# A change to a kernel

A Trainium2 kernel in raw Bass. Each change is traced through the code before it is run; then its result is given, and at the end why.

## The inputs

From the reference program:

~~~python
kernel_name = 'mk_decoder_preln_d2_seqx_r4_5f9f77'
~~~

The reference program's inputs, by name, type and shape:

~~~text
x: float32 [8, 112, 512]
ctx_2048: float32 [8, 375, 512]
mask_BxS2_ik0: int32 [8, 375]
mask_BxS2_bk0: bool [8, 375]
L0_attn_wq: float32 [512, 512]
L0_attn_bq: float32 [512]
L0_attn_wk: float32 [512, 512]
L0_attn_bk: float32 [512]
L0_attn_wv: float32 [512, 512]
L0_attn_bv: float32 [512]
L0_attn_wo: float32 [512, 512]
L0_attn_bo: float32 [512]
L0_xattn_Wq: float32 [512, 512]
L0_xattn_bq: float32 [512]
L0_xattn_Wk: float32 [512, 512]
L0_xattn_bk: float32 [512]
L0_xattn_Wv: float32 [512, 512]
L0_xattn_bv: float32 [512]
L0_xattn_Wo: float32 [512, 512]
L0_xattn_bo: float32 [512]
L0_xattn_ln_gamma: float32 [512]
L0_xattn_ln_beta: float32 [512]
L0_xattn_residual_scale: float32 []
L0_ffn_ln1_w: float32 [512]
L0_ffn_ln2_w: float32 [512]
L0_ffn_Wq: float32 [512, 4096]
L0_ffn_Wk: float32 [512, 512]
L0_ffn_Wv: float32 [512, 512]
L0_ffn_Wo: float32 [4096, 512]
L0_ffn_Wr: float32 [512, 32]
L0_ffn_expert_bias: float32 [32]
L0_ffn_Wg: float32 [32, 512, 256]
L0_ffn_Wu: float32 [32, 512, 256]
L0_ffn_Wd: float32 [32, 256, 512]
L0_ffn_Wsg: float32 [512, 256]
L0_ffn_Wsu: float32 [512, 256]
L0_ffn_Wsd: float32 [256, 512]
L1_attn_Wq: float32 [512, 512]
L1_attn_Wk: float32 [512, 512]
L1_attn_Wv: float32 [512, 512]
L1_attn_Wo: float32 [512, 512]
L1_attn_learnable_bias: float32 [32, 256]
L1_attn_softmax_offset: float32 [32]
L1_xattn_norm_w: float32 [512]
L1_xattn_wq: float32 [512, 512]
L1_xattn_wk: float32 [512, 512]
L1_xattn_wv: float32 [512, 512]
L1_xattn_wo: float32 [512, 512]
L1_xattn_wg: float32 [512, 512]
L1_ffn_w_gate: float32 [2048, 512]
L1_ffn_w_up: float32 [2048, 512]
L1_ffn_w_down: float32 [512, 2048]
~~~

## The kernel

This version passes the check below. Parts that the changes do not touch are left out, as marked.

~~~python
from collections import namedtuple
from contextlib import ExitStack, contextmanager
import numpy as np
import concourse.bass as bass
from concourse import mybir
F32 = mybir.dt.float32
F32R = mybir.dt.float32r
BF16 = mybir.dt.bfloat16
I32 = mybir.dt.int32
U8 = mybir.dt.uint8
ALU = mybir.AluOpType
ACT = mybir.ActivationFunctionType
AX_X = mybir.AxisListType.X
P = 128
B, S, D = 8, 112, 512
KC = D // P
T = B * S
NH = 2
HB = B // NH
HT = T // NH
# ... lines 21 to 26 left out
E_MOE, TOPK, EI = 32, 8, 256
NC = EI // P
NP_ = 3
HP = P // 2
# ... lines 31 to 34 left out
NR = 4
# ... lines 36 to 43 left out
HR = D + E_MOE
EW = 2 * KC * EI + NC * D
FFN = 2048
NG = 4
GQ = 8
# ... lines 49 to 70 left out
NROW = _at
# ... lines 72 to 81 left out
class Early:
# ... lines 83 to 91 left out
    def split_high(self, act, loaded, hi_done):
        act.wait_ge(loaded, 16 * len(self.raws))
        for raw, hi in zip(self.raws, self.his):
            act.activation(hi, raw, ACT.Copy).then_inc(hi_done, 1)
# ... lines 96 to 102 left out
class Norm:
    def __init__(self, nc, g, name, src, kind, eps2=0.0, w=None, keep=None, rows=None, ready=0, loads=(),
                 arrived=None):
        self.loads, self.arrived = loads, arrived
# ... lines 107 to 113 stand in the diff
        self.ahead, self.first = (), None
        (self.stats_done, self.aggr_done, self.var_done, self.rstd_done, self.h_done, self.ssq_done, self.ms_done,
         self.rrms_done, self.y_done, self.tr_done, self.hi_done, self.lo_done, self.early_in, self.early_hi,
         self.early_lo) = map(sem, ("stats", "aggr", "var", "rstd", "h", "ssq", "ms", "rrms", "y", "tr", "hi", "lo",
                                    "early_in", "early_hi", "early_lo"))
    def begin(self, ctx, early, ahead=(), first=None):
        ctx.enter_context(self.stack)
        self.early, self.ahead, self.first = early, ahead, first
# ... lines 122 to 127 left out
    def moments(self, dve, b):
        dve.wait_ge(self.stats_done, b + 1)
        dve.bn_aggr(self.mv[:, b, :], self.g.stats[:, b, :]).then_inc(self.aggr_done, 1)
        dve.wait_ge(self.aggr_done, b + 1)
        dve.tensor_scalar(self.var[:, b:b + 1], self.mv[:, b, 1:2], 1e-5, None, ALU.add).then_inc(self.var_done, 1)
    def roots(self, pool, b):
        power, one = self.g.const("power")[0:S, 0:1], slice(b, b + 1)
        rstd, ssq, ms, rrms = (t[:, one] for t in (self.rstd, self.ssq, self.ms, self.rrms))
        pool.wait_ge(self.var_done, b + 1)
        pool.tensor_tensor(rstd, self.var[:, one], power, ALU.pow).then_inc(self.rstd_done, 1)
        if self.kind == "ln_rms":
            pool.wait_ge(self.rstd_done, b + 1)
            pool.tensor_tensor(ssq, rstd, rstd, ALU.mult).then_inc(self.ssq_done, 1)
            pool.wait_ge(self.ssq_done, 2 * b + 1)
            pool.tensor_tensor(ssq, ssq, self.mv[:, b, 1:2], ALU.mult).then_inc(self.ssq_done, 1)
            pool.wait_ge(self.ssq_done, 2 * b + 2)
            pool.tensor_scalar(ms, ssq, self.eps2, None, ALU.add).then_inc(self.ms_done, 1)
            pool.wait_ge(self.ms_done, b + 1)
            pool.tensor_tensor(rrms, ms, power, ALU.pow).then_inc(self.rrms_done, 1)
    def rows(self, dve, b):
        dve.wait_ge(self.rstd_done, b + 1)
        dve.tensor_scalar(self.h[:, b, :], self.src[:, b, :], self.mv[:, b, 0:1], self.rstd[:, b:b + 1],
                          ALU.subtract, ALU.mult).then_inc(self.h_done, 1)
        if self.kind == "ln_rms":
            dve.wait_ge(self.rrms_done, b + 1)
            dve.wait_ge(self.h_done, b + 1)
            dve.scalar_tensor_tensor(self.y[:, b, :], self.h[:, b, :], self.rrms[:, b:b + 1], self.w,
                                     ALU.mult, ALU.mult).then_inc(self.y_done, 1)
# ... lines 156 to 201 left out
    def gpsimd(self, pool):
# ... lines 203 to 209 left out
        pool.tensor_tensor(self.rstd[:, :], self.var[:, :], self.g.const("power")[0:S, :], ALU.pow).then_inc(self.rstd_done, 1)
        self.early.split_low(pool, self.early_hi, self.early_lo)
    def scalar(self, act):
        g = self.g
        def transposed_high(b):
            act.wait_ge(self.tr_done, b + 1)
            act.activation(g.hT_hi[:, :, b * S:(b + 1) * S], g.bank[b][:, 0:KC * S].rearrange("p (k s) -> p k s", k=KC),
                           ACT.Copy).then_inc(self.hi_done, 1)
        if self.arrived:
            pieces = len(self.early.raws)
            act.wait_ge(self.arrived, 16 * pieces)
            for b in range(B):
                if b < pieces:
                    act.activation(self.early.his[b], self.early.raws[b], ACT.Copy).then_inc(self.early_hi, 1)
# ... lines 224 to 227 left out
        self.early.split_high(act, self.early_in, self.early_hi)
        for b in range(2, B):
            transposed_high(b)
    def transposes(self, pe, at, to):
        g, ready = self.g, self.h_done if self.kind == "ln" else self.y_done
        if self.first and at == 0:
            pe.wait_ge(self.first.consts_in, 16)
        for b in range(at, to):
            pe.wait_ge(ready, b + 1)
            for k in range(KC):
                t = pe.transpose(g.bank[b][:, k * S:(k + 1) * S], self.y[:, b, k * P:(k + 1) * P],
                                 g.const("ident")[0:S, 0:S])
            t.then_inc(self.tr_done, 1)
def mm3(pe, out, w_hi, w_lo, x_hi, x_lo, first, last):
    pe.matmul(out, w_hi, x_hi, start=first, stop=False)
# ... lines 243 to 249 stand in the diff
        sem = ctx.enter_context(semaphores(nc, name))
        raw, w_hi, w_lo = weights
        if also:
# ... lines 253 to 255 left out
        if early:
            early_in, early_hi, early_lo = map(sem, ("early_in", "early_hi", "early_lo"))
        raw_in = [sem("raw_in0"), sem("raw_in1")]
        hi_done, lo_done, mm_done, out_done = map(sem, ("hi", "lo", "mm", "out"))
# ... lines 260 to 287 left out
        def _(sp):
# ... lines 289 to 296 left out
            if spill:
                sp.dma_start(spill[1], spill[0]).then_inc(spill[2], 16)
# ... lines 299 to 315 left out
        def _(act):
            def split_high(i, u):
                act.wait_ge(raw_in[u], 16 * i)
                act.activation(w_hi[:, u, :], raw[:, u, :], ACT.Copy).then_inc(hi_done, 1)
            def also_part(i):
                return also_raw[:, bass.ds(i * AW, AW)] if also_arrived else also_raw[:, :]
            def body(i, last):
                if value and last:
                    act.wait_ge(v_in, 16)
                    act.activation(v_hi[:, :, :], v_raw[:, :, :], ACT.Copy).then_inc(v_hi_done, 1)
                for u in range(2):
# ... lines 327 to 329 left out
                    for t in range(NH if rope and not near else 0):
                        r = 2 * u + t
                        act.wait_ge(mm_done, done_by(i, r))
                        act.wait_ge(out_done, 4 * i + r + 1)
                        act.activation(turned[0:64, r, :], g.bank[r][64:P, 0:HT], ACT.Copy).then_inc(swap_done, 1)
                        act.activation(turned[64:P, r, :], g.bank[r][0:64, 0:HT], ACT.Copy).then_inc(swap_done, 1)
                if also:
# ... lines 337 to 340 left out
                    act.activation(also_all_hi[:, bass.ds(i * AW, AW)], also_part(i), ACT.Copy).then_inc(also_hi, 1)
# ... lines 342 to 344 left out
            if early and not early.reuses:
                early.split_high(act, early.arrived or early_in, early_hi)
            if early and early.reuses:
                act.wait_ge(mm_done, 2 * M)
                early.split_high(act, early_in, early_hi)
            if parts:
                act.wait_ge(spill[2], 16)
# ... lines 352 to 357 stand in the diff
                    act.activation(v_out[:, b, :], g.bank[4 + b % 4][0:S, :], ACT.Sigmoid).then_inc(v_done, 1)
        @block.gpsimd
        def _(pool):
            norm.gpsimd(pool)
            pool.sem_inc(lo_done, 2)
            if value and hd == 16:
# ... lines 364 to 368 left out
            def body(i, last):
                if value and last:
# ... lines 371 to 391 left out
        def _(dve):
            norm.vector(dve)
            dve.sem_inc(out_done, 4)
            if needs:
                dve.wait_ge(needs, 16)
            def body(i, last):
                for u in range(2):
                    for t in range(NH):
# ... lines 400 to 409 left out
                        elif bias is not None:
                            dve.tensor_scalar(dst, g.bank[r][:, 0:HT], bias[:, 2 * i + u:2 * i + u + 1] if isinstance(i, int) else
                                              bias[:, bass.ds(2 * i + u, 1)], scale or 1.0,
                                              ALU.add, ALU.mult).then_inc(out_done, 1)
                        else:
                            dve.tensor_scalar(dst, g.bank[r][:, 0:HT], scale or 1.0, None,
                                              ALU.mult).then_inc(out_done, 1)
                    if rope:
                        for t in range(NH):
# ... lines 419 to 421 left out
                            dve.tensor_tensor(out[:, 2 * i + u, t * HT:(t + 1) * HT], cosd[:, r, :], turned[:, r, :],
                                              ALU.add).then_inc(out_done, 1)
# ... lines 424 to 428 left out
            if value:
                for b in range(B if heads is not None else 0):
                    dve.wait_ge(v_mm, b + 1)
                    src = g.bank[4 + b % 4][0:S, :]
                    if parts:
                        dve.wait_ge(part_done, b + 1)
                        dve.tensor_tensor(parts[1](b), src, parts[0](b).bitcast(F32), ALU.subtract).then_inc(v_done, 1)
# ... lines 436 to 445 left out
        def _(pe):
# ... lines 447 to 454 left out
            for t in range(NH):
                pe.wait_ge(norm.lo_done, HB * (t + 1))
                for u in range(2):
                    pe.wait_ge(norm.early_lo, u + 1)
                    unit(0, u, t)
                    if t == 0 and u == 0:
                        norm.transposes(pe, norm.front, B)
            with pe.Fori(1, M // 2) as i:
                for u in range(2):
                    pe.wait_ge(lo_done, 2 * i + u + 1)
                    for t in range(NH):
                        pe.wait_ge(out_done, 4 * i + 2 * u + t + 1)
                        unit(i, u, t)
            if value:
                pe.wait_ge(v_lo_done, 1)
                for b in range(B):
                    if b >= 4:
                        pe.wait_ge(v_done, b - 3)
                    for k in range(KC):
                        x = mm3(pe, g.bank[4 + b % 4][0:S, :], g.hT_hi[:, k, b * S:(b + 1) * S],
# ... lines 475 to 481 stand in the diff
    NK = S + 1 if sink is not None else S
    with ExitStack() as ctx:
        def sb(n, shape, dt=F32):
            return ctx.enter_context(nc.sbuf_tensor(f"{name}_{n}", shape, dt))
# ... lines 486 to 490 left out
        pT = sb("pT", [NK, 4, 4, S])
        r_few = sb("r_few", [P, S])
# ... lines 493 to 499 stand in the diff
        ps_s, ps_t, ps_o, ps_y = g.bank[0:4], g.bank[4:6], g.bank[6], g.bank[7]
        (wo_in, q_done, s_done, sr_done, top_done, sub_done, exp_done, t_done, pT_done, pv_done, few_done, rT_mm,
         r_done, oT_done, y_done, add_done, bo_done, sink_set) = map(sem, (
# ... lines 503 to 505 left out
        assert nc.sbuf_base <= (GATE_AT if sink is not None else ROWS_AT) - PAIR
        block = ctx.enter_context(nc.Block())
        def head_rows(j):
            return slice(HD * j, HD * (j + 1))
        def rounds(n):
            if SG == 1:
# ... lines 512 to 519 left out
        def _(pool):
# ... lines 521 to 527 left out
            if sink is not None:
                pool.tensor_copy(s_rows[:, :, :, :, S], sink.rearrange("p (g j h) -> p g j h", g=2, j=4)).then_inc(sink_set, 1)
            for n in range(N):
                if n >= SG + 2 and (n - 2) % SG == 0:
                    following.roots(pool, (n - 2) // SG - 1)
                for j in range(4):
                    if sink is not None and n == 0 and j == 0:
# ... lines 535 to 538 left out
            for b in range((N - 3) // SG, B - 1):
                following.roots(pool, b)
        @block.scalar
        def _(act):
            def take_q(b):
# ... lines 544 to 550 stand in the diff
                act.activation(p_rows[:, n % 2, j], p_rows[:, n % 2, j], ACT.Exp).then_inc(exp_done, 1)
            def turned(n, j):
                act.wait_ge(t_done, 4 * n + j + 1)
                if n:
                    act.wait_ge(pv_done, n)
                act.activation(pT[:, j], ps_t[j % 2][0:NK, 0:4 * S].rearrange("p (h s) -> p h s", h=4), ACT.Copy
                               ).then_inc(pT_done, 1)
            def inverses(b):
                act.wait_ge(rT_mm, b + 1)
                if b:
                    act.wait_ge(oT_done, b)
# ... lines 562 to 568 stand in the diff
            for n in range(N):
                for j in range(4):
                    turned(n, j)
                if n + 1 < N:
                    for j in range(4):
# ... lines 574 to 581 stand in the diff
                dve.wait_ge(s_done, n + 1)
                if n >= 2:
                    dve.wait_ge(sub_done, 4 * (n - 2) + j + 1)
                dve.scalar_tensor_tensor(s_rows[:, n % 2, j, :, 0:S],
                                         ps_s[j][0:S, 0:4 * S].rearrange("p (h s) -> p h s", h=4), scale,
                                         bias(n % SG, j), ALU.mult, ALU.add).then_inc(sr_done, 1)
                dve.wait_ge(sr_done, 4 * n + j + 1)
                dve.tensor_reduce(top[:, n % 2, j, :], s_rows[:, n % 2, j], AX_X, ALU.max).then_inc(top_done, 1)
            def few_inverses(b):
                dve.wait_ge(pv_done, SG * (b + 1))
                if b:
                    dve.wait_ge(rT_mm, b)
                dve.reciprocal(r_few[:, :], ps_y[:, 0:S]).then_inc(few_done, 1)
            def heads_out(b):
                dve.wait_ge(pv_done, SG * (b + 1))
                dve.wait_ge(r_done, b + 1)
# ... lines 598 to 601 left out
            def add(b):
# ... lines 603 to 605 left out
                dve.tensor_tensor(x[:, b, :], ps_y[0:S, :], x[:, b, :], ALU.add).then_inc(add_done, 1)
# ... lines 607 to 611 left out
            if bias_in:
                dve.wait_ge(bias_in, 16)
# ... lines 614 to 618 left out
            for n in range(N):
# ... lines 620 to 628 left out
                if ends:
                    if b:
                        following.rows(dve, b - 1)
# ... lines 632 to 634 left out
        def _(pe):
            def scores(n):
                b = n // SG
# ... lines 638 to 648 stand in the diff
                pe.wait_ge(exp_done, 4 * n + j + 1)
                if 4 * n + j >= 2:
                    pe.wait_ge(pT_done, 4 * n + j - 1)
                for r in range(4):
                    t = pe.transpose(ps_t[j % 2][0:NK, r * S:(r + 1) * S], p_rows[:, n % 2, j, r, :],
                                     g.const("ident")[0:S, 0:S])
                t.then_inc(t_done, 1)
            def values(n):
                b = n // SG
                pe.wait_ge(pT_done, 4 * n + 4)
                if n % SG == 0 and b:
                    pe.wait_ge(oT_done, b)
                for r, (c, i) in enumerate(rounds(n)):
                    for j in range(4):
                        at = HD * ((4 * c + j) * SG + i)
# ... lines 664 to 700 left out
def cross_attention(nc, g, name, x, qT, ctx_dram, context, w_hi, w_lo, wo_dram, kind, k_bias=None, v_bias=None,
# ... lines 702 to 704 left out
    clip = kind == "clip"
    with ExitStack() as ctx:
        def sb(n, shape, dt=F32):
            return ctx.enter_context(nc.sbuf_tensor(f"{name}_{n}", shape, dt))
# ... lines 709 to 715 left out
        r_T = sb("r_T", [P, KC, S])
# ... lines 717 to 721 left out
        if clip:
            s_clip = sb("s_clip", [CW, 4, CK, S])
            p_sum = sb("p_sum", [CW, 2, 4, S])
            part_sum, p_sum_done, ones_done = map(sem, ("part_sum", "p_sum", "ones"))
# ... lines 726 to 730 left out
            clip_done, beta_done, st_done, mv_done, var_done, rstd_done, sc_done = map(
                sem, ("clip", "beta", "st", "mv", "var", "rstd", "sc"))
# ... lines 733 to 741 left out
        ps_s, ps_kv, ps_o, ps_y = g.bank[0:4], g.bank[4:6], g.bank[6], g.bank[7]
        assert nc.sbuf_base <= (ROWS_AT if clip else GATE_AT - 4 * EW)
        block = ctx.enter_context(nc.Block())
        def by_head(ap):
            return ap.rearrange("p (c s) -> p c s", s=S)
# ... lines 747 to 755 left out
        def _(pool):
# ... lines 757 to 760 left out
            def root(b):
                pool.wait_ge(var_done, b + 1)
                pool.tensor_tensor(rstd[:, :], var[:, :], g.const("power")[0:S, 0:1], ALU.pow).then_inc(rstd_done, 1)
            def chunk_sum(b, c):
# ... lines 765 to 767 left out
                if n >= 2:
                    pool.wait_ge(ones_done, n - 1)
# ... lines 770 to 775 left out
            for b in range(B):
                if clip:
# ... lines 778 to 785 left out
                    pool.tensor_tensor(x[:, b, :], x[:, b, :], norm.beta, ALU.add).then_inc(beta_done, 1)
                    if b:
                        following.roots(pool, b - 1)
# ... lines 789 to 798 stand in the diff
                pool.tensor_copy(r_wide[:, :, :], r_den[:, :].unsqueeze(2).broadcast_to([S, H, HD])
                                 ).then_inc(wide_done, 1)
        @block.scalar
        def _(act):
            def split_high(b):
# ... lines 804 to 806 left out
                act.activation(c_hi[b % 2][:, :, :], c_raw[:, :, :], ACT.Copy).then_inc(c_hi_done, 1)
            def exponent(b, h):
                n = H * b + h
                if clip:
# ... lines 811 to 826 left out
        def _(dve):
# ... lines 828 to 857 left out
            def turned(b, h):
# ... lines 859 to 862 left out
                dve.tensor_copy(pT[:, h // 4 % 2, h % 4], by_head(ps_s[h % 4][0:CW, 0:CK * S])).then_inc(pT_done, 1)
            def inverse(b):
                dve.wait_ge(exp_done, H * (b + 1))
                if b:
                    dve.wait_ge(wide_done, b)
                dve.reciprocal(r_den[:, :], den[:, b % 2, :]).then_inc(rd_done, 1)
# ... lines 869 to 881 stand in the diff
                dve.tensor_tensor(oT[:, :, :], by_head(ps_o[:, 0:KC * S]), r_T[:, :, :], ALU.mult).then_inc(oT_done, 1)
            def rows_of(b):
                dve.wait_ge(y_done, b + 1)
                if clip:
                    dve.scalar_tensor_tensor(y_rows[:, :], ps_y[0:S, :], norm.rs, norm.bo_rs,
                                             ALU.mult, ALU.add).then_inc(rows_done, 1)
                else:
                    dve.tensor_tensor(y_rows[:, :], ps_y[0:S, :], gate[:, b, :], ALU.mult).then_inc(rows_done, 1)
            def add(b):
                dve.wait_ge(rows_done, b + 1)
                if clip:
# ... lines 893 to 901 left out
            def finish(b):
                if clip:
                    dve.wait_ge(sc_done, b + 1)
                    dve.wait_ge(rstd_done, b + 1)
                    dve.wait_ge(beta_done, b + 1)
                    dve.scalar_tensor_tensor(x[:, b, :], scaled[:, :], rstd[:, 0:1], x[:, b, :], ALU.mult, ALU.add
# ... lines 908 to 915 stand in the diff
                for j in range(4):
                    clip_scores(b, j)
                keys_values(b + 1, 0)
                keys_values(b + 1, 1)
                if b:
                    rows_of(b - 1)
# ... lines 922 to 939 stand in the diff
                    inverse(b - 1)
                for h in range(4):
# ... lines 942 to 951 left out
                    top(b, h)
                if b:
# ... lines 954 to 961 stand in the diff
                turned(b, 6)
                turned(b, 7)
                keys_values(b + 1, 2)
# ... lines 965 to 970 stand in the diff
                    keys_values(b + 1, 2 * c)
            for m in range(UN):
                keys_values(0, m)
            for b in range(B):
                if clip:
                    clip_batch(b)
                else:
                    max_batch(b)
# ... lines 979 to 985 stand in the diff
        @block.tensor
        def _(pe):
# ... lines 988 to 1008 left out
            def head_rows(j):
                return slice(HD * j, HD * (j + 1))
# ... lines 1011 to 1040 left out
            def values(b, c):
# ... lines 1042 to 1045 left out
                if clip:
# ... lines 1047 to 1050 left out
                for kc in range(CK):
                    for j in range(4):
                        o = pe.matmul(ps_o[head_rows(j), at], v[:, b % 2, kc, HD * (4 * c + j):HD * (4 * c + j + 1)],
                                      pT[:, c % 2, j, kc, :], start=(kc == 0), stop=(kc == CK - 1))
                o.then_inc(pv_done, 1)
# ... lines 1056 to 1062 stand in the diff
                                  start=True, stop=True)
                d.then_inc(ones_done, 1)
            def spread(b):
                pe.wait_ge(wide_done, b + 1)
                if b:
                    pe.wait_ge(rows_done, b)
                for c in range(KC):
                    r = pe.matmul(ps_y[:, c * S:(c + 1) * S], r_wide[:, 4 * c:4 * c + 4, :], g.const("ident")[0:S, 0:S],
                                  start=True, stop=True)
                r.then_inc(rT_mm, 1)
            def out_rows(b):
                pe.wait_ge(oT_done, b + 1)
                for k in range(KC):
                    y = pe.matmul(ps_y[0:S, :], oT[:, k, :], wo[:, k, :], start=(k == 0), stop=(k == KC - 1))
# ... lines 1077 to 1130 left out
def group_attention(nc, g, name, x2, q, kT, v_parts, weights, wq_dram, wo_dram, rope, causal, refill):
# ... lines 1132 to 1136 left out
    scale = float(P) ** -0.5
    with ExitStack() as ctx:
        def sb(n, shape, dt=F32):
            return ctx.enter_context(nc.sbuf_tensor(f"{name}_{n}", shape, dt))
# ... lines 1141 to 1154 left out
        ps_st, ps_q, ps_o, ps_y = g.bank[0:2], g.bank[2:4], g.bank[4:6], g.bank[6:8]
        raw_in = [sem("raw_in0"), sem("raw_in1")]
        (wh_done, wl_done, qm_done, swap_done, sin_done, cos_done, q_done) = map(sem, (
# ... lines 1158 to 1197 left out
        def _(pool):
# ... lines 1199 to 1214 left out
            def probabilities(n, u):
                pool.wait_ge(r_done, 2 * n + u + 1)
# ... lines 1217 to 1239 left out
        def _(act):
            def split_high(i):
# ... lines 1242 to 1245 left out
                act.activation(w_hi[:, i % 2, :], raw[:, i % 2, :], ACT.Copy).then_inc(wh_done, 1)
            def swap(i):
# ... lines 1248 to 1250 left out
                if i >= 2:
                    act.wait_ge(q_done, i - 1)
                act.activation(turned[0:64, i % 2, :], ps_q[i % 2][64:P, 0:HT], ACT.Copy).then_inc(swap_done, 1)
                act.activation(turned[64:P, i % 2, :], ps_q[i % 2][0:64, 0:HT], ACT.Copy).then_inc(swap_done, 1)
            def output_weights(grp):
                for p in range(4):
# ... lines 1257 to 1261 left out
                    act.activation(wo_hi[:, piece(p)], wo_raw[:, piece(p)], ACT.Copy).then_inc(woh_done, 1)
# ... lines 1263 to 1265 left out
            def turned_rows(n, u):
# ... lines 1267 to 1269 left out
                act.activation(pT_hi[:, u], heads(ps_st[u][0:S]), ACT.Copy).then_inc(ph_done, 1)
            def heads_high(n, u):
# ... lines 1272 to 1274 left out
                act.activation(oT_hi[:, u], heads(ps_o[u]), ACT.Copy).then_inc(oh_done, 1)
# ... lines 1276 to 1297 left out
        def _(dve):
            def cosine(i):
# ... lines 1300 to 1303 left out
                if grp:
                    dve.wait_ge(s_done, 2 * (B * (grp - 1) + HB * (t + 1)))
                dve.tensor_tensor(tokens(q[:, m, t * HT:(t + 1) * HT]), tokens(ps_q[i % 2][:, 0:HT]), table(rope[0]),
                                  ALU.mult).then_inc(cos_done, 1)
            def put_q(i):
# ... lines 1309 to 1311 left out
                now = q[:, m, t * HT:(t + 1) * HT]
                dve.wait_ge(sin_done, i + 1)
                dve.wait_ge(cos_done, i + 1)
                dve.tensor_tensor(now, now, turned[:, i % 2, :], ALU.add).then_inc(q_done, 1)
# ... lines 1316 to 1332 left out
            def denominator(n, u):
# ... lines 1334 to 1336 left out
                dve.reciprocal(r_den[:, u, :], den[:, u, :]).then_inc(r_done, 1)
            def add(n):
# ... lines 1339 to 1342 left out
                dve.tensor_tensor(x2[:, b, :], ps_y[n % 2][0:S, :], x2[:, b, :], ALU.add).then_inc(add_done, 1)
# ... lines 1344 to 1381 left out
        def _(pe):
            def query(i):
# ... lines 1384 to 1389 left out
                for k in range(KC):
                    at = slice(k * P, (k + 1) * P)
                    now = slice(t * HT, (t + 1) * HT)
# ... lines 1393 to 1395 left out
            def scores(n):
                grp, b = divmod(n, B)
                now = slice(b * S, (b + 1) * S)
                pe.wait_ge(q_done, UG * grp + (GQ if b < HB else UG))
# ... lines 1400 to 1451 left out
def moe(nc, g, name, x, x_back, x2, w, wr_dram, bias, consts_dram, w_dram, rows_dram, sums_dram):
    with ExitStack() as ctx:
        def sb(n, shape, dt=F32):
            return ctx.enter_context(nc.sbuf_tensor(f"{name}_{n}", shape, dt))
# ... lines 1456 to 1481 left out
        before = sb("before", [S, S], BF16)
# ... lines 1483 to 1490 left out
        row = sb("row", [S, B, TOPK])
# ... lines 1492 to 1513 left out
        rows = [sb(f"slot_rows{i}", [P, HR]) for i in range(NR - 1)]
# ... lines 1515 to 1532 left out
        halves = (slice(0, HP), slice(HP, P))
# ... lines 1534 to 1637 left out
        def _(act):
# ... lines 1639 to 1664 left out
            def weigh_blocks(b):
                act.wait_ge(ob_done, b + 1)
                act.activation(one_blk[:, b % 4], one_blk[:, b % 4].bitcast(F32), ACT.Copy,
                               scale=mconst("token")[0:S, b:b + 1]).then_inc(or_done, 1)
# ... lines 1669 to 1777 left out
                dve.tensor_scalar(over[:, :], mconst("halves")[0:E_MOE], nb[:, 0:1], None, ALU.is_lt).then_inc(nb_step, 1)
# ... lines 1779 to 1846 left out
            dve.tensor_copy(before[:, :], mconst("before")[0:S]).then_inc(c16_done, 1)
# ... lines 1848 to 1936 left out
        def _(pe):
# ... lines 1938 to 2015 left out
            for b in range(B):
                if b % HB == 0:
                    pe.wait_ge(scT_done, b // HB + 1)
# ... lines 2019 to 2095 left out
def experts(nc, g, norm, name, w_dram, E, acc, weights, shares_dram=None):
    U = NH * NC
    DT = NH * KC
    with ExitStack() as ctx:
        def sb(n, shape, dt=F32):
            return ctx.enter_context(nc.sbuf_tensor(f"{name}_{n}", shape, dt))
# ... lines 2102 to 2162 left out
        def _(act):
            def split_high(e, slot, i):
                if i == 0:
                    act.wait_ge(raw_in, 16 * e)
                act.activation(w_hi[:, slot, i * PW:(i + 1) * PW], raw[:, i * PW:(i + 1) * PW], ACT.Copy).then_inc(hi_done, 1)
            def body(e, slot, first, last):
                for n in range(U):
# ... lines 2170 to 2176 left out
                    act.activation(a_hi[:, t, c, :], prod[:, c, :], ACT.Copy).then_inc(ah_done, 1)
# ... lines 2178 to 2215 left out
        def _(pe):
# ... lines 2217 to 2236 left out
            def body(e, slot, first, last):
                if first:
                    pe.wait_ge(norm.early_lo, 2)
                    pe.wait_ge(norm.lo_done, HB)
# ... lines 2241 to 2257 left out
def add_back(nc, g, name, x, acc, out=None):
    with semaphores(nc, name) as sem, nc.Block() as block:
# ... lines 2260 to 2276 left out
        if out is not None:
            @block.sync
            def _(sp):
                for i in range(2):
                    sp.wait_ge(x_done, HB * (i + 1))
# ... lines 2282 to 2285 left out
def transposed(nc, g, name):
    with nc.sbuf_tensor(f"{name}_hT_hi", [P, KC, T], F32R) as hi, nc.sbuf_tensor(f"{name}_hT_lo", [P, KC, T], F32R) as lo:
# ... lines 2288 to 2295 left out
def program(nc, a, out):
    with ExitStack() as ctx:
        def sb(n, shape, dt=F32):
            return ctx.enter_context(nc.sbuf_tensor(n, shape, dt))
        g = Shared()
        g.bank = [ctx.enter_context(nc.psum_tensor(f"bank{i}", [P, 512], F32)) for i in range(8)]
        consts = sb("consts", [P, NCONST])
        rows = sb("late_rows", [P, NROW - NROW0])
# ... lines 2304 to 2306 left out
        g.const = lambda n: consts[:, CONSTS[n][0]:CONSTS[n][0] + CONSTS[n][1]]
        def row(n):
            at, width = ROWS[n]
            return rows0[:, at:at + width] if at < NROW0 else rows[:, at - NROW0:at - NROW0 + width]
        g.row = row
# ... lines 2312 to 2324 left out
        ready = nc.alloc_semaphore("ready")
        x_spilled = nc.dram_tensor("x_spilled", (S, B, D), F32).ap()
        x_out, x_back = nc.alloc_semaphore("x_out"), nc.alloc_semaphore("x_back")
        x_kv_in, x_ctx_in, y_kv_in, y_ctx_in, b_bias_in, y_mask_in = (
            nc.alloc_semaphore(n) for n in ("x_kv_in", "x_ctx_in", "y_kv_in", "y_ctx_in", "b_bias_in", "y_mask_in"))
# ... lines 2330 to 2334 left out
        pvec_in, consts_in = nc.alloc_semaphore("pvec_in"), nc.alloc_semaphore("consts_in")
# ... lines 2336 to 2343 left out
        def small_parts(dve):
            dve.memset(g.ones[:, :], 1.0).then_inc(ready, 1)
            dve.wait_ge(loaded, 16 * 4)
            dve.tensor_scalar(x_high[:, :], x_mask[:, :], 0.5, 100.0, ALU.is_gt, ALU.mult).then_inc(ready, 1)
            dve.tensor_copy(y_valid[:, :], y_mask[:, :]).then_inc(ready, 1)
            dve.tensor_scalar(rs[:, :], g.row("res_scale"), 0.0, 0.3, ALU.max, ALU.min).then_inc(ready, 1)
            dve.wait_ge(ready, 4)
            dve.tensor_scalar(bo_rs[:, :], g.row("x_bo"), rs[:, 0:1], None, ALU.mult).then_inc(ready, 1)
            dve.tensor_scalar(x_high[:, :], x_high[:, :], 50.0, None, ALU.subtract).then_inc(ready, 1)
        def weight_pair(st, name, raw=None):
# ... lines 2354 to 2360 left out
        def expert_weights(st, name, raw):
            return (raw,
                    st.enter_context(nc.sbuf_tensor(f"{name}_w_hi", [P, 2, EW], F32R)),
                    st.enter_context(nc.sbuf_tensor(f"{name}_w_lo", [P, 2, EW], F32R)))
# ... lines 2365 to 2369 left out
        with ExitStack() as st:
            qk = st.enter_context(nc.sbuf_tensor("a_qk", [P, 2 * KC, T], F32))
            v = st.enter_context(nc.sbuf_tensor("a_v", [S, B, D], F32))
            with transposed(nc, g, "a"), ExitStack() as w:
                weights = weight_pair(w, "a")
                norm = Norm(nc, g, "a_norm", x, "ln", rows=norm_rows).begin(w, first_pair(a["a_wqk"], weights), small_loads, first)
                project(nc, g, norm, "a_proj", a["a_wqk"], 2 * KC, qk, weights, bias=pvec[:, 0:8],
                        value=(a["a_wv"], v, 16, 32, g.row("a_bv")[0:S]), meanwhile=small_parts, needs=pvec_in)
# ... lines 2378 to 2383 left out
        with ExitStack() as st:
            q = st.enter_context(nc.sbuf_tensor("x_q", [P, KC, T], F32))
            kv_hi = st.enter_context(nc.sbuf_tensor("x_kv_hi", [P, 2, KC, D], F32R))
            kv_lo = st.enter_context(nc.sbuf_tensor("x_kv_lo", [P, 2, KC, D], F32R))
            context = context_parts(st, "x")
            with transposed(nc, g, "x"), ExitStack() as w:
                weights = weight_pair(w, "x", x_raw)
                kv_raw = w.enter_context(nc.sbuf_tensor("x_kv_raw", [P, 2 * KC * D], F32))
                x_norm.begin(w, first_pair(a["x_wq"], weights), [(kv_raw[:, :], a["x_wkv"], x_kv_in),
                                                                 (context[0][:, :, :], a["ctxT"][0], x_ctx_in)])
                project(nc, g, x_norm, "x_proj", a["x_wq"], KC, q, weights, bias=pvec[:, 8:12], scale=32 ** -0.5,
                        also=(a["x_wkv"], kv_raw, flat(kv_hi), flat(kv_lo), x_kv_in),
                        early=Early([a["ctxT"][0]], *([c[:, :, :]] for c in context), arrived=x_ctx_in))
# ... lines 2397 to 2402 left out
        with ExitStack() as st:
# ... lines 2404 to 2410 left out
            with transposed(nc, g, "f"):
                with ExitStack() as w:
                    f_norm.begin(w, first_pair(a["f_wk"], weights))
                    project(nc, g, f_norm, "f_k", a["f_wk"], NG, kT, weights, rope=rope, value=(a["f_wv"], None, NG, P, None),
                            early=first_pair(a["f_wq"][0], weights, reuses=True), parts=v_parts,
                            spill=(x[:, :, :], x_spilled, x_out))
                with nc.sbuf_tensor("f_q", [P, GQ, T], F32) as q:
                    group_attention(nc, g, "f_att", x2, q, kT, v_parts, weights, a["f_wq"], a["f_wo"], rope,
                                    causal, refill=(x[:, :, :], x_spilled, x_back))
        moe(nc, g, "m", x, x_back, x2, g.row("ln2_w")[0:S], a["m_wr"], g.row("expert_bias")[0:S], a["m_consts"],
            a["m_w"], m_rows, m_sums)
        to_mixture.close()
        y_bias = ctx.enter_context(nc.sbuf_tensor("y_bias", [P, B * S2], BF16))
        norm_w = ctx.enter_context(nc.sbuf_tensor("norm_w", [P, D], F32))
        with ExitStack() as st:
# ... lines 2426 to 2431 stand in the diff
                def mask_to_bias(dve):
                    dve.wait_ge(y_mask_in, 32)
                    dve.tensor_scalar(y_bias[:, :], y_mask_row[:, :], 1.0, -NEG, ALU.subtract, ALU.mult)
                h = w.enter_context(nc.sbuf_tensor("b_norm_h", [S, B, D], F32))
                norm = Norm(nc, g, "b_norm", x, "ln", rows=h).begin(
                    w, first_pair(a["b_wqk"], weights),
                          ahead=[(bias[:, :, :], a["b_bias"], b_bias_in),
# ... lines 2439 to 2452 stand in the diff
            kv_lo = st.enter_context(nc.sbuf_tensor("y_kv_lo", [P, 2, KC, D], F32R))
            context = context_parts(st, "y")
            with transposed(nc, g, "y"), ExitStack() as w:
                weights = weight_pair(w, "y", y_raw)
                kv_raw = w.enter_context(nc.sbuf_tensor("y_kv_raw", [P, 2 * KC * D], F32))
                y_norm.begin(w, first_pair(a["y_wq"], weights), [(kv_raw[:, :], a["y_wkv"], y_kv_in),
                                                                 (context[0][:, :, :], a["ctxT"][0], y_ctx_in)])
                project(nc, g, y_norm, "y_proj", a["y_wq"], KC, q, weights, scale=32 ** -0.5,
                        value=(a["y_wg"], gate, None, None, None), also=(a["y_wkv"], kv_raw, flat(kv_hi), flat(kv_lo), y_kv_in),
                        early=Early([a["ctxT"][0]], *([c[:, :, :]] for c in context), arrived=y_ctx_in))
            z_raw = nc.alloc_sbuf_tensor_at("z_raw", [P, EW], F32, offset=GATE_AT - 4 * EW)
            z_norm = Norm(nc, g, "z_norm", x, "ln", rows=norm_rows, ready=B - 1, arrived=z_raw_in,
                          loads=[(z_raw[:, i * PW:(i + 1) * PW], a["z_w"][0, :, i * PW:(i + 1) * PW]) for i in range(NP_)])
            cross_attention(nc, g, "y_att", x, q, a["ctxT"], context, kv_hi, kv_lo, a["y_wo"], "max", mask_cols=y_valid,
                            mask_row=y_bias, gate=gate, following=z_norm)
# ... lines 2468 to 2524 left out
    put_m("halves", np.tile(np.arange(T // HP)[None, :] * HP, (P, 1)).astype(np.float32))
# ... lines 2526 to 2581 left out
~~~

## The check

Each version is built for the chip and then run in the instruction-level simulator with its race detector on. The run must end, and the outputs must be finite and agree with the reference within bounds. A version can fail by a data race, a semaphore race, a deadlock, NaN or inf, wrong values, a read of memory that it has not written, or a refusal by the build. The simulator fills memory that was never written with NaN and refuses most reads of bytes that still belong to an earlier tile.

## Change 1, to the kernel above

~~~diff
--- before.py
+++ after.py
@@ -107,7 +107,7 @@
         self.stack = ExitStack()
         sem = self.stack.enter_context(semaphores(nc, name))
         self.g, self.src, self.kind, self.eps2, self.w, self.ready = g, src, kind, eps2, w, ready
-        self.front = ready or HB
+        self.front = ready or B
         self.y = rows
         self.h = keep if kind == "ln_rms" else rows
         self.mv, self.var, self.rstd, self.ssq, self.ms, self.rrms = g.norm
@@ -243,7 +243,8 @@
     pe.matmul(out, w_hi, x_lo, start=False, stop=False)
     return pe.matmul(out, w_lo, x_hi, start=False, stop=last)
 def project(nc, g, norm, name, w_dram, M, out, weights, bias=None, scale=None, rope=None, value=None, also=None,
-            early=None, meanwhile=None, parts=None, spill=None, needs=None):
+            early=None, meanwhile=None, parts=None, spill=None, needs=None,
+            halve=None):
     with ExitStack() as ctx:
         def sb(n, shape, dt=F32):
             return ctx.enter_context(nc.sbuf_tensor(f"{name}_{n}", shape, dt))
@@ -352,6 +353,11 @@
                 for b in range(B):
                     act.wait_ge(v_mm, b + 1)
                     act.activation(parts[0](b), g.bank[4 + b % 4][0:S, :], ACT.Copy).then_inc(part_done, 1)
+            if halve:
+                q_half, scales = halve
+                act.wait_ge(out_done, 4 + KC * NH)
+                for h in range(2):
+                    act.activation(q_half[:, h], out[:, 0:KC, 0:S], ACT.Copy, scale=scales[:, h:h + 1])
             if value and heads is None:
                 for b in range(B):
                     act.wait_ge(v_mm, b + 1)
@@ -475,7 +481,7 @@
                                 g.hT_lo[:, k, b * S:(b + 1) * S], v_hi[:, k, :], v_lo[:, k, :], k == 0, k == KC - 1)
                     x.then_inc(v_mm, 1)
 def self_attention(nc, g, name, x, qT, kT, v, heads, scale, bias, wo_dram, tables_dram, wo_bias=None, sink=None, bias_in=None,
-                   halves=None, following=None):
+                   halves=None, q_even=None, following=None):
     SG = heads // 16
     N = B * SG
     HD = 32
@@ -493,7 +499,7 @@
         r_T = sb("r_T", [P, KC, S])
         oT = sb("oT", [P, KC, S])
         if SG == 2:
-            q_half = sb("q_half", [P, 2, 2, KC, S])
+            q_half = (q_even, sb("q_odd", [P, 2, KC, S]))
         tables = sb("tables", [P, 4 * SG * HD + KC * P])
         one_of = tables[:, 0:4 * SG * HD].rearrange("p (h e) -> p h e", e=HD)
         spread_to = tables[:, 4 * SG * HD:].rearrange("p (c m) -> p c m", c=KC)
@@ -544,7 +550,7 @@
                 if b >= 2:
                     act.wait_ge(s_done, SG * (b - 1))
                 for i in range(2):
-                    act.activation(q_half[:, b % 2, i], qT[:, :, b * S:(b + 1) * S], ACT.Copy,
+                    act.activation(q_half[b % 2][:, i], qT[:, :, b * S:(b + 1) * S], ACT.Copy,
                                    scale=halves[:, i:i + 1]).then_inc(q_done, 1)
             def exponent(n, j):
                 act.wait_ge(sub_done, 4 * n + j + 1)
@@ -562,7 +568,6 @@
                 act.activation(r_T[:, :, :], ps_y[:, 0:KC * S].rearrange("p (c s) -> p c s", c=KC), ACT.Copy
                                ).then_inc(r_done, 1)
             if SG == 2:
-                take_q(0)
                 take_q(1)
             for j in range(4):
                 exponent(0, j)
@@ -574,8 +579,8 @@
                         exponent(n + 1, j)
                 if n % SG == SG - 1:
                     inverses(n // SG)
-                if SG == 2 and n % 2 and n // 2 + 2 < B:
-                    take_q(n // 2 + 2)
+                if SG == 2 and n % 2 == 0 and 2 <= n // 2 + 1 < B:
+                    take_q(n // 2 + 1)
         @block.vector
         def _(dve):
             def scale_bias_max(n, j):
@@ -638,11 +643,11 @@
                 now = slice(b * S, (b + 1) * S)
                 if n:
                     pe.wait_ge(sr_done, 4 * n)
-                if SG == 2:
-                    pe.wait_ge(q_done, 2 * b + 2)
+                if SG == 2 and b:
+                    pe.wait_ge(q_done, 2 * b)
                 for r, (c, i) in enumerate(rounds(n)):
                     for j in range(4):
-                        q = qT[head_rows(j), c, now] if SG == 1 else q_half[head_rows(j), b % 2, i, c, :]
+                        q = qT[head_rows(j), c, now] if SG == 1 else q_half[b % 2][head_rows(j), i, c, :]
                         s = pe.matmul(ps_s[j][0:S, r * S:(r + 1) * S], q, kT[head_rows(j), c, now], start=True, stop=True)
                 s.then_inc(s_done, 1)
             def turn(n, j):
@@ -789,10 +794,10 @@
                     if b == B - 1:
                         root(b)
                     continue
+                if b:
+                    following.roots(pool, b - 1)
                 if b + 2 < B:
                     split_low(b + 2)
-                if b:
-                    following.roots(pool, b - 1)
                 pool.wait_ge(rd_done, b + 1)
                 if b:
                     pool.wait_ge(rT_mm, b)
@@ -869,13 +874,17 @@
             def spread(b):
                 dve.wait_ge(rT_mm, b + 1)
                 dve.tensor_copy(r_T[:, :, :], by_head(ps_y[:, 0:KC * S])).then_inc(r_done, 1)
+            def inverse_sums(b, c):
+                dve.wait_ge(ones_done, 4 * b + c + 1)
+                dve.reciprocal(r_T[:, c, :], ps_y[:, c * S:(c + 1) * S]).then_inc(r_done, 1)
             def heads_out(b):
                 if clip:
-                    dve.wait_ge(ones_done, 4 * b + 4)
-                    dve.reciprocal(r_T[:, :, :], by_head(ps_y[:, 0:KC * S])).then_inc(r_done, 1)
+                    inverse_sums(b, 2)
+                    inverse_sums(b, 3)
+                    dve.wait_ge(r_done, KC * b + KC)
                 else:
                     spread(b)
-                dve.wait_ge(r_done, b + 1)
+                    dve.wait_ge(r_done, b + 1)
                 dve.wait_ge(pv_done, 4 * b + 4)
                 if b:
                     dve.wait_ge(y_done, b)
@@ -908,8 +917,6 @@
                                              ).then_inc(add_done, 1)
                 dve.wait_ge(add_done, b + 1)
                 following.row_stats(dve, b)
-                if b < following.ready:
-                    following.moments(dve, b)
             def clip_batch(b):
                 if b:
                     heads_out(b - 1)
@@ -922,18 +929,22 @@
                     add(b - 1)
                 for j in range(4, 8):
                     clip_scores(b, j)
-                if b >= 2:
-                    following.rows(dve, b - 2)
                 if b:
                     finish(b - 1)
                 keys_values(b + 1, 2)
                 for j in range(8, 12):
                     clip_scores(b, j)
+                if b:
+                    following.moments(dve, b - 1)
                 keys_values(b + 1, 3)
                 keys_values(b + 1, 4)
                 for j in range(12, 16):
                     clip_scores(b, j)
+                inverse_sums(b, 0)
+                inverse_sums(b, 1)
                 keys_values(b + 1, 5)
+                if b >= 2:
+                    following.rows(dve, b - 2)
                 keys_values(b + 1, 6)
             def max_batch(b):
                 if b:
@@ -954,8 +965,6 @@
                     rows_of(b - 1)
                 turned(b, 4)
                 turned(b, 5)
-                if b >= 2:
-                    following.rows(dve, b - 2)
                 if b:
                     add(b - 1)
                     finish(b - 1)
@@ -965,6 +974,11 @@
                 for c in range(2, KC):
                     for j in range(4):
                         top(b, 4 * c + j)
+                    if b:
+                        if c == 2:
+                            following.moments(dve, b - 1)
+                        else:
+                            following.rows(dve, b - 1)
                     keys_values(b + 1, 2 * c - 1)
                     for j in range(4):
                         turned(b, 4 * c + j)
@@ -979,7 +993,8 @@
             if not clip:
                 inverse(B - 1)
             heads_out(B - 1)
-            following.rows(dve, B - 2)
+            if clip:
+                following.rows(dve, B - 2)
             rows_of(B - 1)
             add(B - 1)
             finish(B - 1)
@@ -1056,7 +1071,7 @@
             def sums(b, c):
                 pe.wait_ge(p_sum_done, KC * b + c + 1)
                 if c == 0 and b:
-                    pe.wait_ge(r_done, b)
+                    pe.wait_ge(r_done, KC * b)
                     pe.wait_ge(rows_done, b)
                 for j in range(4):
                     d = pe.matmul(ps_y[head_rows(j), c * S:(c + 1) * S], g.ones[0:CW, 0:HD], p_sum[:, c % 2, j, :],
@@ -2426,6 +2441,7 @@
             qk = st.enter_context(nc.sbuf_tensor("b_qk", [P, 2 * KC, T], F32))
             v = st.enter_context(nc.sbuf_tensor("b_v", [S, B, 2 * D], F32))
             bias = st.enter_context(nc.sbuf_tensor("b_bias", [S, 32, S], F32))
+            q_even = st.enter_context(nc.sbuf_tensor("b_q_even", [P, 2, KC, S], F32))
             with transposed(nc, g, "b"), ExitStack() as w:
                 weights = weight_pair(w, "b")
                 y_mask_row = w.enter_context(nc.sbuf_tensor("y_mask_row", [P, B * S2], U8))
@@ -2439,14 +2455,14 @@
                                  (y_mask_row[:, :], a["y_mask_row"].partition_broadcast(P), y_mask_in),
                                  (norm_w[:, :], a["norm_w"].partition_broadcast(P), y_mask_in)])
                 project(nc, g, norm, "b_proj", a["b_wqk"], 2 * KC, qk, weights, rope=(g.const("cos16"), g.const("sin16"), 8),
-                        value=(a["b_wv"], v, 32, 16, None), meanwhile=mask_to_bias)
+                        value=(a["b_wv"], v, 32, 16, None), meanwhile=mask_to_bias, halve=(q_even, g.const("halves")))
             gate = nc.alloc_sbuf_tensor_at("y_gate", [S, B, D], F32, offset=GATE_AT)
             y_raw = nc.alloc_sbuf_tensor_at("y_raw", [P, 2, KC * P], F32, offset=GATE_AT - PAIR)
             y_norm = Norm(nc, g, "y_norm", x, "ln_rms", eps2=1e-6, w=norm_w[0:S], keep=gate, rows=norm_rows, ready=B - 1,
                           arrived=y_raw_in, loads=[(y_raw[:, u, :], a["y_wq"][u]) for u in range(2)])
             self_attention(nc, g, "b_att", x, qk[:, 0:KC], qk[:, KC:2 * KC], v, 32, 16 ** -0.5,
                            lambda sg, j: bias[:, 16 * sg + 4 * j:16 * sg + 4 * j + 4, :], a["b_wo"],
-                           a["spread8"], sink=g.row("offset")[0:S], bias_in=b_bias_in, halves=g.const("halves"), following=y_norm)
+                           a["spread8"], sink=g.row("offset")[0:S], bias_in=b_bias_in, halves=g.const("halves"), q_even=q_even, following=y_norm)
         with ExitStack() as st:
             q = st.enter_context(nc.sbuf_tensor("y_q", [P, KC, T], F32))
             kv_hi = st.enter_context(nc.sbuf_tensor("y_kv_hi", [P, 2, KC, D], F32R))
~~~

### Trace

1. The diff, hunk by hunk.
   - `Norm.front` becomes `ready or B`, which moves where the transposes into `bank[0..7]` are issued.
   - `project` gains `halve`: two ACT copies of `out[:, 0:KC, 0:S]` into `q_half` after `out_done`.
   - `self_attention`: `q_half` is a pair (`q_even`, `q_odd`). `take_q(0)` goes, later `take_q` calls move, and the `q_done` targets drop by 2.
   - `cross_attention` Pool, max branch: `following.roots` goes ahead of `split_low`.
   - DVE, clip: the reciprocal of `ps_y` (bank 7) is cut into four `inverse_sums`. Chunks 0 and 1 run in `clip_batch`, 2 and 3 in `heads_out`. `r_done` rises 4 per batch.
   - `moments` leaves `finish`; `rows` moves in both branches.
   - PE `sums` waits for `r_done` at `KC * b`.
   - `program` allocates `b_q_even` and passes it.

2. `front`. For a norm with `ready=0`, `norm.transposes(pe, norm.front, B)` is now `range(8, 8)`, empty. The other call, from 0, lies in lines left out. If it runs 0 to `front`, all eight transposes precede `unit(0, 0, 0)`, which writes bank 0 after `norm.lo_done >= 4`. Each transpose waits only for `h_done` or `y_done`, which DVE raises with no matmul in the visible chain. Norms with `ready=7` are unchanged. No fault shows.

3. `halve`. DVE starts with `dve.sem_inc(out_done, 4)` and adds four per `i`. PE waits `4 * i + 2 * u + t + 1` for the slot used one trip earlier, so unit (i,u,t) leaves `out_done` at 4+4i+2u+t+1. Chunks 0..3 are i=0,1; the last unit, (1,1,1), gives 12. The wait is `4 + KC * NH` = 12. Only DVE raises this semaphore in the printed lines, and its queue is FIFO.
   - Shapes: `q_half[:, h]` is [128,4,112], as is `out[:, 0:KC, 0:S]`. The scale is a [P,1] column of `halves`, the operand `take_q` used.
   - The two copies have no increment. Their reader is PE in the next `nc.Block()`, as `mask_to_bias` writes `y_bias` for a later block with no increment. How a block closes is not printed, so this keeps a small doubt.

4. `take_q`. ACT now starts with `take_q(1)`, giving `q_done` = 2. `scores` for b=1 waits for 2, b=2 for 4, b=7 for 14.
   - `take_q(2)` overwrites `q_even` after `s_done >= 2`, so both score groups of batch 0 are finished. `take_q(3)` waits for 4, which covers `q_odd`.
   - Trips: n=2 takes 2, n=4 takes 3, n=12 takes 7; n=14 gives 8 and is skipped.
   - Can ACT be stuck before `take_q(2)`? It first needs `turned(2, j)` and `exponent(3, j)`. Those need `turn(2)` and `scores(3)`, both free of batch 2. PE issuing `scores(4)` before `turn(2)` would close a cycle. The PE loop is left out; one group of lookahead does not do that.

5. Space. `q_half` was 2·2·4·112·4 = 7168 bytes per partition. Now it is 3584 outside and 3584 inside, so attention is equal. The projection grows by 3584 bytes; its total cannot be formed.

6. Moments and rows, max branch. In batch b≥1, `finish(b - 1)` issues `row_stats(b-1)`; at c=2 `moments(b-1)` follows, at c=3 `rows(b-1)`. That covers 0..6, and the tail call is now clip only, so nothing is done twice.
   - `rows(b-1)` waits for `rstd_done >= b` from Pool's `roots(b-1)`, which needs `var_done >= b`, raised at c=2.
   - Pool reaches iteration b after `rd_done >= b`, from `inverse(b - 1)`, earlier in the same DVE batch. No cycle. `split_low(b + 2)` is needed for the next batch's projections.

7. Moments and rows, clip branch. `moments(b-1)` follows `finish(b - 1)` for b=1..7, giving 0..6. `rows(b-2)` covers 0..5 and the tail does 6. `roots(b-2)` is in Pool iteration b-1, ahead of `rows(b-2)` in DVE batch b. This closes.

8. `r_done` counts in clip. Batch b adds 1 for each chunk, so the end value is 4b+4, matching `dve.wait_ge(r_done, KC * b + KC)`. PE `sums(b, 0)` waits for 4b, the end of batch b-1. At b=1 this is 4, at b=7 it is 28. DVE has done `rows_of(b - 1)` before `inverse_sums(b, 0)`, so `rows_done >= b` is available to PE. The new write of `r_T` follows the multiply of batch b-1 through `y_done` in `rows_of`. Counts close.

9. Is bank 7 quiet when `inverse_sums` reads it? DVE: `dve.wait_ge(ones_done, 4 * b + c + 1)`, then `dve.reciprocal(r_T[:, c, :], ps_y[:, c * S:(c + 1) * S])`. For b=0, c=0 this opens at `ones_done` = 1, when only columns 0..111 have been written.
   - PE next writes `ps_y[head_rows(j), c * S:(c + 1) * S]` for c=1,2,3: columns 112..447 of the same 2 KiB bank, all four quadrants over j. The only waits on `r_done` and `rows_done` stand under `if c == 0 and b`. For c=1..3 PE waits only for `p_sum_done`.
   - The old code waited for `4 * b + 4` before its one read, so no group of that batch was still to come.

10. Can another chain order these? `inverse_sums(b, 0)` and `(b, 1)` stand after `clip_scores(b, 15)`. That orders DVE after PE's score matmuls for head 15 and whatever PE issued before them, perhaps sums 0 and 1.
    - Sums 3 needs `p_sum` of heads 12..15, so it needs `exponent(b, 15)`, which itself follows `clip_scores(b, 15)`. It therefore cannot complete before DVE reaches the inverses. ACT and Pool wait for `clip_scores`, not for the reciprocals.
    - A PE wait on the reciprocals or on something DVE does after them, such as `keys_values(b + 1, 5)`, would order a later sum. With banks 4 and 5 alternating, unit 6 needs only unit 4 emptied, which precedes the inverses. PE's loop body is left out, so a late placement of sums 3 behind the last key/value units cannot be excluded, but no printed wait supplies it.
    - Sums 2 needs heads 8..11 only and is likewise unordered, unless PE issued it before the scores of head 15.

11. Do disjoint columns excuse it? The Trainium skill's PSUM page says that TensorE writing and VectorE reading one bank and quadrant together raises `PSUM_COLLISION`, even at disjoint columns, and that protection must go by bank and quadrant. The reciprocal spans all 128 partitions, so it meets every quadrant the sums write. Legality is otherwise fine: one PSUM input, output in SBUF.

12. Weighing. Counts, shapes and buffer reuse close. The open parts are the projection's space, block closing and PE's order in self-attention. The finding is the reciprocal of chunks 0 and 1 in bank 7 against PE's later sums of the same batch, first possible in batch 0 of the clip attention, before the b stage runs. The forecast is an unordered PSUM bank conflict, with doubt left by the unseen PE loop.

Verdict before the run: it fails with a data race (chance of passing: 30 in 100).

### Result

The version failed with a data race.

~~~text
PsumBankConflict: PSUM bank conflict (core 0): DVE READ(bank7) and the earlier PE WRITE(bank7) both use PSUM bank 7, partitions 0-31, and nothing orders them: the earlier instruction is PE instruction #1263 and engine DVE is only synchronized with PE instructions through #1250.
Prior Instruction I-4120 :  PE Matmult wait:S[x_att_p_sum]>=2 out=[dt.float32@bank7_set+112:[[512, 32], [1, 112]]] in=[dt.float32@x_att_p_sum_set+448:[[896, 125], [1, 112]], dt.float32@ones_set:[[32, 125], [1, 32]]] start_tensor_calc=True stop_tensor_calc=True tile_size=(128, 32) tile_position=(0, 0) 
Current Instruction I-3147 : DVE Reciprocal wait:S[x_att_ones]>=1 out=[dt.float32@x_att_r_T_set:[[448, 128], [1, 112]]] in=[dt.float32@bank7_set:[[512, 128], [1, 112]]]  update:S[x_att_r]++1
~~~

## Trying a fix

Step 9 names it: DVE's `x_att_ones` >= 1 reciprocal reaches PE #1250, while #1263, sums(0, 1) after `x_att_p_sum` >= 2, writes bank 7. Repair: read each chunk pair after both sums, and hold chunk 2 behind the first pair's reciprocals, keeping them early.

~~~diff
--- before.py
+++ after.py
@@ -876,5 +876,5 @@
                 dve.tensor_copy(r_T[:, :, :], by_head(ps_y[:, 0:KC * S])).then_inc(r_done, 1)
             def inverse_sums(b, c):
-                dve.wait_ge(ones_done, 4 * b + c + 1)
+                dve.wait_ge(ones_done, 4 * b + c // 2 * 2 + 2)
                 dve.reciprocal(r_T[:, c, :], ps_y[:, c * S:(c + 1) * S]).then_inc(r_done, 1)
             def heads_out(b):
@@ -1074,4 +1074,6 @@
                     pe.wait_ge(r_done, KC * b)
                     pe.wait_ge(rows_done, b)
+                if c == 2:
+                    pe.wait_ge(r_done, KC * b + 2)
                 for j in range(4):
                     d = pe.matmul(ps_y[head_rows(j), c * S:(c + 1) * S], g.ones[0:CW, 0:HD], p_sum[:, c % 2, j, :],
~~~

Chunks 0 and 1 wait for 4b+2, chunks 2 and 3 for 4b+4; PE writes chunk 2 only after `r_done` 4b+2, so bank 7 alternates. A cycle needs DVE to await PE work behind sums 2; in batch 0 the message puts everything DVE awaited by #1250, before sums 1. Later batches likely match. The b-stage's space and `halve` remain untested, so passing is likely, not certain. Chance of passing: 77 in 100.

The patched version passed the check.

The pass confirms that the patch cures the conflict and that the wait at `c == 2` closes no cycle; it was not run on a chip. Neither hunk was tested alone. Chunk 0's reciprocal now waits for chunk 1's sums, so its overlap with them is given up. "Later batches likely match" guessed at PE's loop. Space did not "remain untested": the failing version had already been built.

## Why change 1 failed

The deciding rule, in the message and on the Trainium skill's PSUM page, is to order two engines by bank and quadrant, not by column. Before the change, one read after `4 * b + 4`, with `r_done` and `rows_done` ahead of the next batch's sums, protected these lines. On a chip, such an overlap can end in `PSUM_COLLISION`, and the values read can be wrong.

The trace in hindsight. The forecast was right. Step 9 decided it, and step 11 added the rule by bank and quadrant.

Step 2 is false in "waits only for `h_done` or `y_done`": with `first` set and `at == 0`, PE also waits for `consts_in` at 16. This does not affect the fault.

Step 10 rested on PE's left-out loop. Its "perhaps sums 0 and 1" did not hold for sums 1: the message names the write of `sums(0, 1)`, with nothing to order it before the read.

The failing version's build had already settled the projection's space. The patched version's pass settles, for the check, the doubts over the `halve` copies without an increment and the moved `take_q`, neither of which the patch alters.

To carry over. When one PSUM read after a whole group of matmuls is split into reads per chunk, check that each read waits for every earlier write to that bank and quadrant, and that every later write there waits for the read; disjoint columns do not separate them.
